# A change to a kernel

A Trainium2 kernel in raw Bass. Each change is traced through the code before it is run; then its result is given, and at the end why.

## The inputs

From the reference program:

~~~python
kernel_name = 'mk_conv_preact_d2_conv_nhwc768_r2_1bedc6'
~~~

The reference program's inputs, by name, type and shape:

~~~text
x: float32 [2, 48, 48, 384]
L0_conv_registers: float32 [16, 384]
L0_conv_qkv_w: float32 [1152, 384]
L0_conv_qkv_b: float32 [1152]
L0_conv_out_w: float32 [384, 384]
L0_conv_out_b: float32 [384]
L1_conv_router_w: float32 [4, 384]
L1_conv_router_b: float32 [4]
L1_conv_fc1_w: float32 [4, 96, 384]
L1_conv_fc1_b: float32 [4, 96]
L1_conv_fc2_w: float32 [4, 384, 96]
L1_conv_fc2_b: float32 [4, 384]
~~~

## The kernel

This version passes the check below. Parts that the changes do not touch are left out, as marked.

~~~python
import concourse.bass as bass
import concourse.mybir as mybir
from contextlib import ExitStack
F32, F16 = mybir.dt.float32, mybir.dt.float16
ALU, ACT = mybir.AluOpType, mybir.ActivationFunctionType
AX = mybir.AxisListType.X
IMAGES, H, W, C = 2, 48, 48, 384
N = H * W
P = 128
KC = C // P
HEADS, DH = 4, 32
REGS = 16
WIN = 7
CT_ = 8
TILES = W // CT_
STRIPS = H // 8
SN = H * CT_
KW = CT_ + WIN - 1
X0 = [CT_ * s - 3 for s in range(TILES)]
PADW = W + WIN - 1
CHUNK = P
LEAD, TAIL = 3 * KW + REGS, 3 * KW
SLOTW = LEAD + STRIPS * CHUNK + TAIL
RUN = LEAD + CHUNK + TAIL
SROWS, TROWS = 120, 122
GROUPS, EPS = 32, 1e-5
WS = 16.0
SCORE = DH ** -0.5 / WS ** 2
BIG, MSCALE = 32768.0, 4096.0
EXPERTS, HID = 4, 96
STAGES = IMAGES * KC
TOK = N // P
SLABS = IMAGES * TILES
GN_STEPS = KC * STRIPS
# ... lines 35 to 37 left out
def slot(s):
    return s % 4
def build(nc, x, wqkv, wo, fc1, fc2, rw, regs, qkb, bv, ob, fb1, fb2, rb, qtab, ktab, gmat, ident16, tri, pick, out):
    ctx = ExitStack()
    with ctx:
        sb = lambda name, shape, dt=F32: ctx.enter_context(nc.sbuf_tensor(name, shape, dt))
        sem = lambda name: ctx.enter_context(nc.semaphore(name))
        X = sb("X", [P, IMAGES * KC * N])
        XH = sb("XH", [P, 2 * KC * N], F16)
        QS = sb("QS", [P, HEADS, N], F16)
        KB = sb("KB", [P, HEADS, 4, SLOTW], F16)
        WQ = sb("WQ", [P, KC, 2, KC, C], F16)
        WO = sb("WO", [P, 2, KC, C], F16)
        OS = sb("OS", [P, 2, N], F16)
        VR = sb("VR", [P, 2, STRIPS, P])
        PT = sb("PT", [P, 3, HEADS * 14 * CT_])
        KT = sb("KT", [P, 3, 2, TILES, CHUNK], F16)
        KU = sb("KU", [P, 2, 2, 8, PADW], F16)
        QT = sb("QT", [P, 2, 2, SN], F16)
# ... lines 57 to 61 left out
        G = sb("G", [P, KC, C])
        WR = sb("WR", [P, KC, C])
        ID16 = sb("ID16", [P, P], F16)
        ONE = sb("ONE", [P, DH])
        RR = sb("RR", [P, KC * REGS])
        RG = sb("RG", [P, 2, KC, REGS], F16)
        KR = sb("KR", [P, 2, KC, REGS], F16)
        VRG = sb("VRG", [REGS, C])
        MX = sb("MX", [P, 2, 3, HEADS])
        MXH = sb("MXH", [P, 2, 3, 2 * HEADS], F16)
        MT = sb("MT", [2 * HEADS, 2, SN], F16)
        ST6 = sb("ST6", [P, KC, TILES, 6])
        RC = sb("RC", [P, SN // DH])
        BVH = sb("BVH", [P, 2, KC], F16)
        SM = sb("SM", [P, 64])
        ps = ctx.enter_context(nc.psum_tensor("ps", [P, 8, 512], F32))
# ... lines 78 to 86 left out
        raw_g = [WR[:, :, :].rearrange("p k n -> p (k n)"),
                 VR[:, :, :, :].rearrange("p a b n -> p (a b n)")[:, 0:KC * C], osf[:, 0:KC * C]]
        raw_o = osf[:, KC * C:2 * KC * C]
        wq_part = lambda g, part: WQ[:, g, part, :, :].rearrange("p k n -> p (k n)")
        XH2 = KB[:, :, :, :].rearrange("p h s n -> p (h s n)")[:, 0:2 * KC * N]
# ... lines 92 to 95 left out
        PICK = extra[:, 64 + C:64 + 2 * C]
# ... lines 97 to 102 left out
        qf = QS[:, :, :].rearrange("p h n -> p (h n)")
# ... lines 104 to 116 left out
        ptf = PT[:, :, :].rearrange("p a n -> p (a n)").bitcast(F16)
        vrf = VR[:, :, :, :].rearrange("p a b n -> p (a b n)").bitcast(F16)
        CT = [q16[:, 0:N], vrf[:, 0:N]]
        CS = [q16[:, N:N + TOK * 96].rearrange("p (t n) -> p t n", t=TOK), ptf[:, 0:TOK * 96].rearrange("p (t n) -> p t n", t=TOK)]
        qscr = nc.dram_tensor("qscr", [2, P, N], F16, kind="Internal").ap()
        kscr = nc.dram_tensor("kscr", [2, P, TILES, STRIPS, CHUNK], F16, kind="Internal").ap()
        vscr = nc.dram_tensor("vscr", [H, PADW, P], F32, kind="Internal").ap()
# ... lines 124 to 126 left out
        tile_rows = lambda ap: ap.rearrange("p (s r) -> p s r", s=TILES)
# ... lines 128 to 137 left out
        def tmp_block(n, k):
            return GT_[:, k, :].rearrange("p (s r) -> p s r", s=TILES) if n < 2 else GT_[:, k, :]
        def pool_lows(n, blk):
            return sum(STRIPS * len(POOL_K[i]) for i in range(n)) + blk * len(POOL_K[n])
        def dve_lows(n, blk):
            return n * GN_STEPS + blk * KC - pool_lows(n, blk)
        def wait(eng, what, count):
            if count > 0:
                eng.wait_ge(what, count)
        names = """r_in c_in g_in i_in wo_in t_in whi wlo wohi wolo rhi rlo b16 zeros vpad bvhi bvlo bv_mm obx pads ones kr_mm kr_hi kr_lo vr_mm vr_sb krg
            gn_st gn_mm gn_var gn_sd gn_par gn_hi gn_t gn_lo_p gn_lo_v ob_add
            k_mm k_hi k_lo q_mm q_hi q_lo v_mm v_sb o_mm op_done s_mm mx mxh t_mm t_ev st_mm exd pv sumt rinv norm os_hi os_lo
            vreg_in chain f_in fhi flo b2_in b2z b2s moe_in lg_mm ex_in ex_out comb csz ct_mm ct_sb
            h_mm cb_mm ge hf hh hl y_mm y_done y_out""".split()
# ... lines 152 to 158 stand in the diff
        def kb_count(gi, s):
            if s in (2, 3):
                return 48 * (gi + 1)
            return 128 * gi + (64 if s < 2 else 128)
        K_BANK = (4, 6, 2, 3, 5, 7)
        V_BANK = (2, 3, 2, 3, 2, 3)
        Q_BANK = lambda s: 2 + s % 2
        OP_BANK = lambda gi, s, j: (6, 5, 7)[j] if gi < STAGES - 1 or s % 2 == 0 else (2, 3, 4)[j]
        ST_BANK = lambda n: 2 + n % 2
# ... lines 168 to 174 stand in the diff
            return bass.AP(flat.tensor, flat.offset, [list(flat.ap[0]), [CT_, TILES], [PADW, 8], [1, KW]])
        block = ctx.enter_context(nc.Block())
        @block.sync
        def _(sp):
            sp.dma_start(raw_g[0], wqkv[:, 0, :]).then_inc(w_in[0], 16)
            for c in range(KC):
                sp.dma_start(xs(0, c, 0, N), x[0, :, c, :]).then_inc(x_in[0][c], 16)
            for g in (1, 2):
                sp.dma_start(raw_g[g], wqkv[:, g, :]).then_inc(w_in[g], 16)
            sp.dma_start(raw_o, wo).then_inc(s_["wo_in"], 16)
            sp.dma_start(QS[96:120, :, :], qtab.unsqueeze(1).broadcast_to([24, HEADS, N])).then_inc(s_["t_in"], 16)
            for i in range(4):
                sp.dma_start(KB[96:TROWS, :, i, :], ktab[1].unsqueeze(1).broadcast_to([26, HEADS, SLOTW])).then_inc(s_["t_in"], 16)
            for c in range(KC):
                sp.dma_start(xs(1, c, 0, N), x[1, :, c, :]).then_inc(x_in[1][c], 16)
            def keys_out(gi, a):
                wait(sp, s_["k_lo"], 6 * gi + a + 1)
                wait(sp, s_["krg"], 3 * gi + 3)
                for part in range(2):
                    sp.dma_start(kscr[part, :, :, a, :], KT[:, a % 3, part, :, :]).then_inc(kw_out[a % 3], 16)
            def keys_in(gi, s):
                if s in (0, 1, 4, 5):
                    kind = {0: 0, 1: 1, 4: 1, 5: 2}[s]
                    sp.dma_start(KB[112:120, :, slot(s), :], ktab[kind, 16:24].unsqueeze(1).broadcast_to([8, HEADS, SLOTW])
                                 ).then_inc(kb_in[slot(s)], 16)
                for j, part in enumerate((0, 1, 0)):
                    sp.dma_start(KB[DH * j:DH * (j + 1), :, slot(s), LEAD:LEAD + STRIPS * CHUNK],
                                 kscr[part, :, s, :, :].rearrange("(h d) a n -> d h (a n)", d=DH)).then_inc(kb_in[slot(s)], 16)
            def queries_in(gi, s):
                wait(sp, q_out[s % 2], 48 * gi + 16 * (s // 2 + 1))
                for j, part in enumerate((0, 0, 1)):
                    sp.dma_start(QS[DH * j:DH * (j + 1), :, s * SN:(s + 1) * SN],
                                 qscr[part].rearrange("(h d) n -> d h n", d=DH)[:, :, s * SN:(s + 1) * SN]).then_inc(qs_in[s], 16)
            def values_in(gi, s):
                for t in {s, min(s + 1, TILES - 1)}:
                    wait(sp, v_out[t % 2], 144 * gi + 48 * (t // 2 + 1))
                wait(sp, s_["pv"], 36 * gi + 6 * (s - 1))
# ... lines 212 to 218 stand in the diff
                for i in range(3):
                    wait(sp, kw_out[i], 64 * gi + 64)
                if gi == 0:
                    wait(sp, s_["t_in"], 16 * 5)
                wait(sp, s_["st_mm"], 36 * gi)
                for s in range(4):
                    keys_in(gi, s)
# ... lines 226 to 230 left out
                if gi == 4:
                    sp.dma_start(wr_flat, fc1).then_inc(s_["f_in"], 16)
                if gi == STAGES - 1:
                    for i in range(2):
                        wait(sp, v_out[i], 144 * STAGES)
                    for src, dst in ((fc2, f2raw), (rw, rwraw)):
                        sp.dma_start(dst, src).then_inc(s_["f_in"], 16)
                    for j in range(3):
                        sp.dma_start(b2raw[DH * j:DH * j + EXPERTS, :], fb2).then_inc(s_["b2_in"], 16)
                    sp.dma_start(PICK[0:96, :], pick).then_inc(s_["moe_in"], 16)
                for s in range(4):
                    if s < 2:
                        wait(sp, s_["st_mm"], 36 * gi + 6 * (s + 1))
                        keys_in(gi, s + 4)
                    values_in(gi, s + 2)
            wait(sp, s_["st_mm"], 36 * STAGES)
            sp.dma_start(TRI.rearrange("p i j -> p (i j)"), tri).then_inc(s_["moe_in"], 16)
            for m in range(SLABS):
                wait(sp, s_["y_done"], KC * (m + 1))
                img, a = divmod(m, TILES)
                xi = X[:, img * KC * N:(img + 1) * KC * N].rearrange("p (k n) -> p k n", k=KC)
                sp.dma_start(out[img, :, :, a * SN:(a + 1) * SN], xi[:, :, a * SN:(a + 1) * SN]).then_inc(s_["y_out"], 16)
            sp.wait_ge(s_["y_out"], 16 * SLABS)
        @block.gpsimd
        def _(pool):
# ... lines 256 to 259 left out
            pool.dma_start(ID16[:, :], ident16).then_inc(s_["i_in"], 16)
# ... lines 261 to 263 left out
            for side in (0, W + 3):
                pool.dma_start(vscr[:, side:side + 3, :], SUMT[0:H, :]).then_inc(s_["vpad"], 16)
            nc.gpsimd.memset(KU[:, :, :, :, 0:3], 0.0).then_inc(s_["pads"], 1)
            nc.gpsimd.memset(KU[:, :, :, :, W + 3:PADW], 0.0).then_inc(s_["pads"], 1)
            nc.gpsimd.memset(KB[0:96, :, :, 0:LEAD], 0.0).then_inc(s_["pads"], 1)
            nc.gpsimd.memset(KB[0:96, :, :, SLOTW - TAIL:SLOTW], 0.0).then_inc(s_["pads"], 1)
# ... lines 270 to 274 left out
            def register_keys(gi):
                wait(pool, s_["kr_lo"], min(gi, 2) + 1)
                for i in range(3):
                    wait(pool, kw_out[i], 64 * gi)
                    for part in range(2):
                        last = nc.gpsimd.tensor_copy(KT[:, i, part, :, CHUNK - REGS:CHUNK],
                                                     KR[:, part, gi % KC, :].unsqueeze(1).broadcast_to([P, TILES, REGS]))
                    last.then_inc(s_["krg"], 1)
            def queries_out(gi, s):
                wait(pool, s_["q_lo"], 6 * gi + s + 1)
                pool.dma_start(qscr.rearrange("a p n -> p a n")[:, :, s * SN:(s + 1) * SN], QT[:, s % 2, :, :]).then_inc(q_out[s % 2], 16)
            def values_out(gi, s):
                wait(pool, s_["v_sb"], 6 * gi + s + 1)
                wait(pool, s_["pv"], 36 * gi)
                for b in range(KC):
                    pool.dma_start(vscr[16 * b:16 * b + 16, CT_ * s + 3:CT_ * s + 3 + CT_, :], VT[:, s % 2, b, :]).then_inc(v_out[s % 2], 16)
            def register_values(gi):
                wait(pool, s_["vr_sb"], min(gi, 2) + 1)
                wait(pool, s_["pv"], 36 * gi)
# ... lines 294 to 296 left out
                for i in range(2):
                    pool.dma_start(VR[P - REGS:P, i, :, :], VRG[:, g * P:(g + 1) * P].unsqueeze(1).broadcast_to([REGS, STRIPS, P])
                                   ).then_inc(s_["vreg_in"], 16)
            def maxima_in(gi, s):
                wait(pool, s_["t_ev"], 6 * gi + s + 1)
                for part in range(2):
                    pool.dma_start(QS[SROWS + part:SROWS + part + 1, :, s * SN:(s + 1) * SN],
                                   MT[part * HEADS:(part + 1) * HEADS, s % 2, :]).then_inc(m_in[s % 2], 16)
            def low_output(gi, s):
                wait(pool, s_["os_hi"], 6 * gi + s + 1)
                nc.gpsimd.tensor_tensor(OS[:, 1, s * SN:(s + 1) * SN], ON[:, s % 2, :], OS[:, 0, s * SN:(s + 1) * SN], ALU.subtract
                                        ).then_inc(s_["os_lo"], 1)
# ... lines 309 to 314 left out
            for gi in range(STAGES):
                if gi == 0:
                    for blk in range(STRIPS):
# ... lines 318 to 323 left out
                for s in range(TILES):
                    queries_out(gi, s)
                for s in range(TILES):
                    values_out(gi, s)
                    if s == 1:
                        register_values(gi)
                    if s in (1, 3):
                        maxima_in(gi, s // 2)
# ... lines 332 to 339 stand in the diff
                            k = a // 2
                            if k in POOL_K[n]:
                                low_half(n, s, k)
                        if gi in (0, 3) and a % 2 == 0:
                            add_bias(gi // KC, a // 2, s)
                low_output(gi, TILES - 1)
            def hidden_low(m):
                for k in range(KC):
                    unit = m * KC + k
                    wait(pool, s_["hf"], unit + 1)
                    wait(pool, s_["hh"], unit + 1)
                    nc.gpsimd.tensor_tensor(HW[:, m % 2, 1, k, :], HF[:, unit % 2, :], HW[:, m % 2, 0, k, :], ALU.subtract).then_inc(s_["hl"], 1)
            wait(pool, s_["v_mm"], 6 * STAGES)
            nc.gpsimd.memset(B2, 0.0).then_inc(s_["b2z"], 1)
            wait(pool, s_["pv"], 36 * STAGES)
# ... lines 355 to 363 left out
        def _(dve):
            V = nc.vector
# ... lines 366 to 372 left out
            def aggregate():
                for c in range(KC):
                    last = V.bn_aggr(mv[:, c, :], ST6[:, c, :, :].rearrange("p s e -> p (s e)"))
                link(last)
                link(V.tensor_tensor(cols["sq"], mv[:, :, 0], mv[:, :, 0], ALU.mult))
                V.tensor_tensor(mv[:, :, 1], mv[:, :, 1], cols["sq"], ALU.add).then_inc(s_["gn_st"], 1)
            def parameters(n, bank):
                wait(dve, s_["gn_mm"], n + 1)
                link(V.tensor_copy(cols["gs"], ps[:, bank, 0:2 * KC]))
# ... lines 382 to 415 left out
            def register_low(g):
                wait(dve, s_["kr_hi"], g + 1)
                V.scalar_tensor_tensor(out=KR[:, 1, g, :], in0=ps[:, 0, 0:REGS], scalar=cols["qkb16"][:, KC + g:KC + g + 1],
                                       in1=KR[:, 0, g, :], op0=ALU.add, op1=ALU.subtract).then_inc(s_["kr_lo"], 1)
            def keys_low(gi, a):
                g = gi % KC
                wait(dve, s_["k_hi"], 6 * gi + a + 1)
                link(V.scalar_tensor_tensor(out=KU[:, a % 2, 1, :, 3:3 + W], in0=ps[:, K_BANK[a], 0:SN].rearrange("p (r c) -> p r c", c=W),
# ... lines 424 to 428 left out
                for part in range(2):
                    last = V.tensor_copy(KT[:, a % 3, part, :, 0:8 * KW].rearrange("p s (r c) -> p s r c", c=KW), windows(a, part))
                last.then_inc(s_["k_lo"], 1)
            def queries_low(gi, s):
                g = gi % KC
                wait(dve, s_["q_hi"], 6 * gi + s + 1)
                V.scalar_tensor_tensor(out=QT[:, s % 2, 1, :], in0=ps[:, Q_BANK(s), 0:SN], scalar=cols["qkb16"][:, g:g + 1],
                                       in1=QT[:, s % 2, 0, :], op0=ALU.add, op1=ALU.subtract).then_inc(s_["q_lo"], 1)
            def projected(gi, s):
# ... lines 438 to 440 left out
                for j in range(KC):
                    wait(dve, s_["o_mm"], 18 * gi + KC * s + j + 1)
                    xj = xs(img, j, s * SN, SN)
                    V.scalar_tensor_tensor(out=xj, in0=ps[:, OP_BANK(gi, s, j), 0:SN], scalar=1 / WS, in1=xj,
                                           op0=ALU.mult, op1=ALU.add).then_inc(s_["op_done"], 1)
            def maximum(gi, s, i):
                wait(dve, s_["s_mm"], 36 * gi + 6 * s + i + 1)
                t, pair = divmod(i, 2)
                V.tensor_reduce(out=MX[:, s % 2, t, 2 * pair:2 * pair + 2], in_=ps[:, S_BANK(s, i), 0:2 * RUN].rearrange("p (h n) -> p h n", h=2),
                                op=ALU.max, axis=AX).then_inc(s_["mx"], 1)
            def split_maxima(gi, s):
                wait(dve, s_["mx"], 36 * gi + 6 * s + 6)
                wait(dve, s_["t_mm"], 6 * gi + s - 1)
# ... lines 454 to 464 stand in the diff
                wait(dve, x_in[0][c], 16)
                for j in range(TILES):
                    last = block_statistics(0, c, j)
            link(last)
            aggregate()
            wait(dve, s_["r_in"], 16)
# ... lines 471 to 478 left out
            for gi in range(STAGES):
# ... lines 480 to 482 left out
                for a in range(STRIPS):
# ... lines 484 to 495 left out
                if gi == 0:
                    keys_low(0, STRIPS - 1)
                for s in range(TILES):
# ... lines 499 to 508 left out
                    if gi == 0 and s == 5:
                        wait(dve, s_["bv_mm"], 1)
                        V.scalar_tensor_tensor(out=cols["obx"], in0=ps[:, 1, 0:KC], scalar=1 / WS, in1=cols["ob"],
# ... lines 512 to 514 left out
                if gi:
                    projected(gi - 1, TILES - 1)
                if gi in (2, 5):
                    parameters(gi // KC + 1, 0)
                for s in range(3):
                    for i in range(6):
                        maximum(gi, s, i)
                    split_maxima(gi, s)
# ... lines 523 to 533 stand in the diff
                                normalised(n, s, a // 2)
                            elif a // 2 not in POOL_K[n]:
                                low_half(n, s, a // 2)
                        if gi in (1, 4) and s in (0, 4, 5):
                            j = {0: 0, 4: 2, 5: 4}[s] + a // 3
                            if gi == 1 and s == 0 and a < 3:
                                wait(dve, x_in[1][a], 16)
                            last = block_statistics(1 if gi == 1 else 0, a % 3, j)
                    if gi == 4 and s == 5:
                        moe_weights_low(1, wr_flat, W1)
                    if gi == 5 and s == 3:
                        moe_weights_low(2, f2raw, W2)
                        moe_weights_low(3, rwraw, RWs)
# ... lines 547 to 552 stand in the diff
                bank = 0 if img == 0 else 5
                bc = lambda ap: ap.unsqueeze(2).broadcast_to([P, TOK, EXPERTS])
                lg = ps[:, bank, 0:TOK * 2 * EXPERTS].rearrange("p (t b e) -> p t b e", b=2, e=EXPERTS)
                link(V.scalar_tensor_tensor(out=LG, in0=lg[:, :, 1, :], scalar=1 / WS,
                                            in1=cols["rb"].unsqueeze(1).broadcast_to([P, TOK, EXPERTS]), op0=ALU.mult, op1=ALU.add))
                link(V.scalar_tensor_tensor(out=LG, in0=lg[:, :, 0, :], scalar=1 / WS, in1=LG, op0=ALU.mult, op1=ALU.add))
                link(V.reduce_max(M1, LG, AX))
                V.tensor_tensor(EX, LG, bc(M1), ALU.subtract).then_inc(s_["ex_in"], 1)
                pair = [P, TOK, EXPERTS, EXPERTS]
                lj, li = LG.unsqueeze(2).broadcast_to(pair), LG.unsqueeze(3).broadcast_to(pair)
                V.tensor_tensor(GTR, lj, li, ALU.is_gt)
                link(V.tensor_tensor(EQ, lj, li, ALU.is_equal))
                link(V.tensor_tensor(EQ, EQ, TRI.unsqueeze(1).broadcast_to(pair), ALU.mult))
# ... lines 566 to 579 left out
            def weigh(m):
                wait(dve, s_["cb_mm"], m + 1)
                for k in range(KC):
                    unit = m * KC + k
                    wait(dve, s_["ge"], unit + 1)
                    wait(dve, s_["hl"], unit - 1)
                    V.tensor_tensor(HF[:, unit % 2, :], ps[:, 2 + k, 0:SN], GE[:, unit % 2, :], ALU.mult).then_inc(s_["hf"], 1)
            def result(m):
                img, a = divmod(m, TILES)
                for j in range(KC):
# ... lines 590 to 592 left out
                    V.scalar_tensor_tensor(out=xj, in0=ps[:, 6 + y % 2, 0:SN], scalar=1 / WS, in1=xj,
# ... lines 594 to 602 left out
            for s in range(2, TILES):
                projected(STAGES - 1, s)
            for m in range(SLABS):
# ... lines 606 to 608 left out
                if m < 2:
                    for i in range(9 * m, 9 * m + 9):
                        last = block_statistics(1, i // 6, i % 6)
                if m == 1:
                    link(last)
# ... lines 614 to 627 left out
        def _(act):
            A = nc.scalar.activation
            def deviation(n):
                wait(act, s_["gn_var"], n + 1)
                A(cols["sd"], cols["var"], ACT.Sqrt).then_inc(s_["gn_sd"], 1)
            def normalised(n, blk, k):
# ... lines 634 to 639 left out
                A(xh_block(n, blk, 0, k), x_block(n, blk, k), ACT.Identity, bias=cols["nb"][:, k:k + 1],
                  scale=cols["rstd"][:, k:k + 1]).then_inc(s_["gn_hi"], 1)
            def weights_high(g):
                wait(act, w_in[g], 16)
                A(wq_part(g, 0), raw_g[g], ACT.Copy, scale=WS).then_inc(s_["whi"], 1)
            def registers_high(g):
# ... lines 646 to 648 left out
                A(KR[:, 0, g, :], ps[:, 0, 0:REGS], ACT.Identity, bias=cols["qkb16"][:, KC + g:KC + g + 1]).then_inc(s_["kr_hi"], 1)
                wait(act, s_["vr_mm"], g + 1)
                A(VRG[:, g * P:(g + 1) * P], ps[0:REGS, 1, 0:P], ACT.Copy, scale=1 / WS).then_inc(s_["vr_sb"], 1)
            def keys_high(gi, a):
                g = gi % KC
                wait(act, s_["k_mm"], 6 * gi + a + 1)
                wait(act, s_["k_lo"], 6 * gi + a - 1)
                A(KU[:, a % 2, 0, :, 3:3 + W], ps[:, K_BANK[a], 0:SN].rearrange("p (r c) -> p r c", c=W), ACT.Identity,
                  bias=cols["qkb16"][:, KC + g:KC + g + 1]).then_inc(s_["k_hi"], 1)
            def queries_high(gi, s):
# ... lines 659 to 664 stand in the diff
                wait(act, v_out[s % 2], 144 * gi + 48 * (s // 2))
                A(VT[:, s % 2, :, :].rearrange("p b n -> p (b n)"), ps[:, V_BANK[s], 0:SN], ACT.Copy, scale=1 / WS).then_inc(s_["v_sb"], 1)
# ... lines 667 to 679 stand in the diff
                A(OS[:, 0, s * SN:(s + 1) * SN], ON[:, s % 2, :], ACT.Copy).then_inc(s_["os_hi"], 1)
            wait(act, s_["c_in"], 16 * 5)
            A(cols["warm"], cols["ob"][:, 0:1], ACT.Square)
            wait(act, s_["r_in"], 16)
            A(RG[:, 0, :, :].rearrange("p k n -> p (k n)"), RR[:, :], ACT.Copy).then_inc(s_["rhi"], 1)
            weights_high(0)
            deviation(0)
            for gi in range(STAGES):
                if 0 < gi < KC:
                    registers_high(gi)
                for a in range(STRIPS):
# ... lines 691 to 699 left out
                if gi == 0:
                    keys_high(0, STRIPS - 1)
                for s in range(TILES):
# ... lines 703 to 705 left out
                    if gi == 0 and s == 3:
                        wait(act, s_["wo_in"], 16)
                        A(WO[:, 0, :, :].rearrange("p k n -> p (k n)"), raw_o, ACT.Copy, scale=WS).then_inc(s_["wohi"], 1)
                        A(BVH[:, 0, :], cols["bv"], ACT.Copy).then_inc(s_["bvhi"], 1)
                if gi in (2, 5):
                    deviation(gi // KC + 1)
                    A(cols["warm"], cols["ob"][:, 0:1], ACT.Exp)
                for s in range(TILES):
                    values_out(gi, s)
                    if s in (1, 3):
                        maxima_out(gi, s // 2)
                n = {2: 1, 5: 2}.get(gi)
# ... lines 718 to 726 stand in the diff
                        if gi == 4 and s == 4 and a == 0:
                            wait(act, s_["f_in"], 16)
                            A(W1.rearrange("p s k n -> p s (k n)")[:, 0], wr_flat, ACT.Copy, scale=WS).then_inc(s_["fhi"], 1)
                        if gi == 5 and s == 2 and a == 5:
                            wait(act, s_["f_in"], 48)
                            A(W2.rearrange("p s k n -> p s (k n)")[:, 0], f2raw, ACT.Copy, scale=WS).then_inc(s_["fhi"], 1)
                            A(RWs.rearrange("p s k n -> p s (k n)")[:, 0], rwraw, ACT.Copy, scale=WS).then_inc(s_["fhi"], 1)
                output_high(gi, TILES - 1)
            wait(act, s_["b2z"], 1)
            wait(act, s_["b2_in"], 48)
            for j in range(3):
                last = A(B2[DH * j:DH * j + EXPERTS, :], b2raw[DH * j:DH * j + EXPERTS, :], ACT.Copy, scale=WS)
            last.then_inc(s_["b2s"], 1)
            def router(img):
                wait(act, s_["ex_in"], img + 1)
                A(EX, EX, ACT.Exp).then_inc(s_["ex_out"], 1)
            def combine_out(img):
                wait(act, s_["ct_mm"], img + 1)
                for q in range(3):
                    last = nc.scalar.copy(CT[img][0:96, q * 2 * SN:(q + 1) * 2 * SN], ct_bank(q))
                last.then_inc(s_["ct_sb"], 1)
            def hidden(m):
                for k in range(KC):
                    unit = m * KC + k
                    wait(act, s_["h_mm"], unit + 1)
                    wait(act, s_["hf"], unit - 1)
                    A(GE[:, unit % 2, :], ps[:, unit % 2, 0:SN], ACT.Gelu, bias=cols["fb1"][:, k:k + 1], scale=1 / WS).then_inc(s_["ge"], 1)
                wait(act, s_["y_mm"], KC * (m - 1))
                for k in range(KC):
                    unit = m * KC + k
                    wait(act, s_["hf"], unit + 1)
                    nc.scalar.copy(HW[:, m % 2, 0, k, :], HF[:, unit % 2, :]).then_inc(s_["hh"], 1)
            router(0)
            A(cols["warm"], cols["ob"][:, 0:1], ACT.Gelu)
# ... lines 761 to 774 left out
        def _(pe):
            mm = nc.tensor.matmul
            def split_product(bank, lhsT, rhs, steps=KC, finish=True):
                for k in range(steps):
                    for n, (a, b) in enumerate(((0, 0), (0, 1), (1, 0))):
                        last = mm(bank, lhsT(a, k), rhs(b, k), start=(k == 0 and n == 0),
                                  stop=(finish and k == steps - 1 and n == 2))
                return last
            def group_means(n, bank):
                wait(pe, s_["gn_st"], n + 1)
                for j in range(KC):
                    for k in range(KC):
                        last = mm(ps[:, bank, 2 * j:2 * j + 2], G[:, k, j * P:(j + 1) * P], mv[:, k, :], start=(k == 0), stop=(k == KC - 1))
                last.then_inc(s_["gn_mm"], 1)
            def registers(g):
# ... lines 790 to 792 left out
                wait(pe, s_["mx"], 36 * g)
                wait(pe, s_["t_ev"], 6 * g)
                split_product(ps[:, 0, 0:REGS], lambda a, k: WQ[:, g, a, k, P:2 * P], lambda b, k: RG[:, b, k, :]).then_inc(s_["kr_mm"], 1)
                split_product(ps[0:REGS, 1, 0:P], lambda a, k: RG[:, a, k, :], lambda b, k: WQ[:, g, b, k, 2 * P:3 * P]
                              ).then_inc(s_["vr_mm"], 1)
            def value_bias():
# ... lines 799 to 801 left out
                for j in range(KC):
                    last = split_product(ps[:, 1, j:j + 1], lambda a, k: WO[:, a, k, j * P:(j + 1) * P], lambda b, k: BVH[:, b, k:k + 1])
                last.then_inc(s_["bv_mm"], 1)
            def keys(gi, a):
# ... lines 806 to 812 left out
                rows = lambda b, k: XH[:, (b * KC + k) * N:(b * KC + k + 1) * N].rearrange("p (s r c) -> p r s c", s=TILES, c=CT_)[:, 8 * a:8 * a + 8]
                split_product(ps[:, K_BANK[a], 0:SN], lambda q, k: WQ[:, gi % KC, q, k, P:2 * P], rows).then_inc(s_["k_mm"], 1)
            def queries(gi, s):
# ... lines 816 to 819 left out
                split_product(ps[:, Q_BANK(s), 0:SN], lambda a, k: WQ[:, gi % KC, a, k, 0:P], lambda b, k: xh1(b, k, s * SN, SN)
                              ).then_inc(s_["q_mm"], 1)
            def project_out(gi, s):
# ... lines 823 to 827 left out
                wait(pe, s_["os_lo"], 6 * gi + s + 1)
                for j in range(KC):
# ... lines 830 to 832 left out
                    split_product(ps[:, OP_BANK(gi, s, j), 0:SN], lambda a, k: WO[:, a, gi % KC, j * P:(j + 1) * P],
                                  lambda b, k: OS[:, b, s * SN:(s + 1) * SN], steps=1).then_inc(s_["o_mm"], 1)
            def values(gi, s, b):
                if b == 0:
                    if s < 2:
                        wait(pe, s_["q_lo"], 6 * gi + 5 + s)
                    else:
                        wait(pe, s_["v_sb"], 6 * gi + s - 1)
                last = split_product(ps[:, V_BANK[s], P * b:P * (b + 1)], lambda a, k: xh1(a, k, s * SN + b * P, P),
                                     lambda q, k: WQ[:, gi % KC, q, k, 2 * P:3 * P])
                if b == KC - 1:
                    last.then_inc(s_["v_mm"], 1)
            def scores(gi, s, i):
# ... lines 846 to 852 stand in the diff
                    wait(pe, s_["k_lo"], 6 * gi + 6)
                    wait(pe, s_["op_done"], 18 * gi - max(0, 5 - i))
# ... lines 855 to 861 stand in the diff
                    for j in range(4):
                        a, q0 = 2 * t + j // 2, s * SN + 128 * t + 32 * j
                        last = mm(ps[32 * j:32 * j + 32, S_BANK(s, i), hh * RUN:(hh + 1) * RUN], QS[0:SROWS, h, q0:q0 + 32],
                                  KB[0:SROWS, h, slot(s), CHUNK * a:CHUNK * a + RUN], start=True, stop=True)
# ... lines 866 to 874 stand in the diff
                if n < 2:
                    wait(pe, s_["v_sb"], 6 * gi + n + 5)
                else:
                    wait(pe, s_["exd"], 36 * gi + n - 1)
                if a == 0:
                    wait(pe, m_in[s % 2], 96 * gi + 32 * (s // 2 + 1))
# ... lines 881 to 896 stand in the diff
                        wait(pe, s_["norm"], 6 * gi + s - 1)
                q0, q1 = query_rows(a)
                w = CT_ * (q1 - q0)
# ... lines 900 to 906 stand in the diff
            group_means(0, 7)
            for gi in range(STAGES):
                if gi < KC:
                    registers(gi)
                if gi == 0:
                    wait(pe, s_["gn_par"], 1)
                for a in range(STRIPS):
                    keys(gi, a)
                if gi in (2, 5):
                    wait(pe, s_["kr_lo"], KC)
                    wait(pe, s_["mx"], 36 * gi)
                    group_means(gi // KC + 1, 0)
                for s in range(TILES):
# ... lines 920 to 924 left out
                if gi:
                    project_out(gi - 1, TILES - 1)
# ... lines 927 to 936 left out
                    wait(pe, s_["gn_par"], gi // KC + 2)
                for s in range(TILES):
                    if s % 2 == 0:
                        if s:
                            maxima_turned(gi, s // 2 - 1)
                        for i in range(6):
                            scores(gi, s // 2, i)
# ... lines 944 to 958 stand in the diff
                xh, bank = (xh1, 0) if img == 0 else (xh2, 5)
                for q in range(3):
                    for t in range(6):
                        at = (6 * q + t) * (2 * EXPERTS)
                        n0 = (6 * q + t) * P
                        for k in range(KC):
                            mm(ps[:, bank, at:at + 2 * EXPERTS], xh(0, k, n0, P), RWs[:, :, k, :], start=(k == 0), stop=False)
                            last = mm(ps[:, bank, at:at + EXPERTS], xh(1, k, n0, P), RWs[:, 0, k, :], start=False, stop=(k == KC - 1))
                    last.then_inc(s_["lg_mm"], 1)
            def combine(img):
                wait(pe, s_["comb"], img + 1)
                for t in range(TOK):
                    last = nc.tensor.transpose(ct_bank(t // 6)[:, t % 6 * P:(t % 6 + 1) * P], CS[img][:, t, :], ID16[:, :])
                last.then_inc(s_["ct_mm"], 1)
            def hidden(m):
                img, a = divmod(m, TILES)
                xh = xh1 if img == 0 else xh2
                for k_ in range(KC):
                    unit = m * KC + k_
                    wait(pe, s_["ge"], unit - 1)
                    split_product(ps[:, unit % 2, 0:SN], lambda q, k: W1[:, q, k, k_ * P:(k_ + 1) * P], lambda b, k: xh(b, k, a * SN, SN)
                                  ).then_inc(s_["h_mm"], 1)
                    if k_ == 0:
# ... lines 982 to 986 left out
                        for j in range(KC):
                            last = mm(ps[:, 2 + j, 0:SN], PICK[0:96, j * P:(j + 1) * P], CT[img][0:96, a * SN:(a + 1) * SN], start=True, stop=True)
                        last.then_inc(s_["cb_mm"], 1)
            def result(m):
                img, a = divmod(m, TILES)
                wait(pe, s_["hl"], KC * (m + 1))
                wait(pe, s_["hh"], KC * (m + 1))
                for j in range(KC):
                    y = m * KC + j
                    bank = ps[:, 6 + y % 2, 0:SN]
                    wait(pe, s_["y_done"], y - 1)
                    split_product(bank, lambda q, k: W2[:, q, k, j * P:(j + 1) * P], lambda b, k: HW[:, m % 2, b, k, :], finish=False)
                    mm(bank, B2[0:96, j * P:(j + 1) * P], CT[img][0:96, a * SN:(a + 1) * SN], start=False, stop=True).then_inc(s_["y_mm"], 1)
            wait(pe, s_["flo"], 3)
            wait(pe, s_["gn_lo_p"], pool_lows(2, STRIPS))
            wait(pe, s_["gn_lo_v"], dve_lows(2, STRIPS))
            wait(pe, s_["mx"], 36 * STAGES)
            logits(0)
            for s in range(TILES):
# ... lines 1006 to 1009 left out
            for m in range(SLABS):
# ... lines 1011 to 1013 left out
                if m == 4:
                    wait(pe, s_["gn_par"], 4)
                    wait(pe, s_["gn_lo_p"], pool_lows(3, STRIPS))
                    wait(pe, s_["gn_lo_v"], dve_lows(3, STRIPS))
# ... lines 1018 to 1025 left out
def query_table():
    import numpy as np
    out = np.zeros((24, TILES, H, CT_), np.float16)
    for r in range(H):
        out[r % 16, :, r, :] = BIG
    for c in range(CT_):
        out[16 + c, :, :, c] = BIG
    return out.reshape(24, N)
def key_tables():
# ... lines 1035 to 1039 left out
    for a in range(STRIPS):
        at = LEAD + CHUNK * a
        for q in range(max(0, 8 * a - 8), min(H, 8 * a + 16)):
            for r in range(8):
                if first(q, H) <= 8 * a + r < first(q, H) + WIN:
                    out[:, q % 16, at + KW * r:at + KW * (r + 1)] = 0
            if q // 8 == a:
                out[:, q % 16, at + 8 * KW:at + CHUNK] = 0
        for kind, s in enumerate((0, 2, TILES - 1)):
            for c in range(CT_):
                f = first(CT_ * s + c, W)
                for i in range(KW):
                    if f <= X0[s] + i < f + WIN:
                        out[kind, 16 + c, at + i:at + 8 * KW:KW] = 0
                out[kind, 16 + c, at + 8 * KW:at + CHUNK] = 0
    return out
def kernel(x, L0_conv_registers, L0_conv_qkv_w, L0_conv_qkv_b, L0_conv_out_w, L0_conv_out_b, L1_conv_router_w,
# ... lines 1057 to 1069 left out
    xc = x.reshape(IMAGES, H, TILES, CT_, KC, P).transpose(0, 5, 4, 2, 1, 3).reshape(IMAGES, P, KC, N)
# ... lines 1071 to 1097 left out
    return np.ascontiguousarray(
        y.reshape(IMAGES, P, KC, TILES, H, CT_).transpose(0, 4, 3, 5, 2, 1).reshape(IMAGES, H, W, C))
~~~

## The check

Each version is built for the chip and then run in the instruction-level simulator with its race detector on. The run must end, and the outputs must be finite and agree with the reference within bounds. A version can fail by a data race, a semaphore race, a deadlock, NaN or inf, wrong values, a read of memory that it has not written, or a refusal by the build. The simulator fills memory that was never written with NaN and refuses most reads of bytes that still belong to an earlier tile.

## Change 1, to the kernel above

~~~diff
--- before.py
+++ after.py
@@ -152,7 +152,8 @@
         s_ = {n: sem(n) for n in names}
         x_in = [[sem(f"x_in{i}{c}") for c in range(KC)] for i in range(IMAGES)]
         w_in = [sem(f"w_in{g}") for g in range(KC)]
-        q_out, v_out, vr_in, m_in = ([sem(f"{n}{i}") for i in (0, 1)] for n in ("q_out", "v_out", "vr_in", "m_in"))
+        q_out, v_out, m_in = ([sem(f"{n}{i}") for i in (0, 1)] for n in ("q_out", "v_out", "m_in"))
+        vr_in = [[sem(f"vr_in{i}{j}") for j in (0, 1)] for i in (0, 1)]
         kw_out = [sem(f"kw_out{i}") for i in range(3)]
         kb_in = [sem(f"kb_in{i}") for i in range(4)]
         qs_in = [sem(f"qs_in{i}") for i in range(TILES)]
@@ -168,7 +169,19 @@
         O_BANK = lambda s: 4 + s % 2
         SUM_BANK = lambda s: 6 + s % 2
         S_BANK = lambda s, i: (0, 1, 4, 6, 5, 7)[i] if s < 3 else i % 2
-        T_BANK = 0
+        PTS = [PT[:, i, :] for i in range(3)] + [QT[:, :, :, :].rearrange("p a b n -> p (a b n)").bitcast(F32)[:, 0:HEADS * 14 * CT_]]
+        def turned_bank(s, t):
+            if s < 2:
+                return ps[0:2 * HEADS, 0, 64 * t:64 * t + 64].bitcast(F16)
+            return ps[32 * t:32 * t + 2 * HEADS, 2, 448:512].bitcast(F16)
+        def score_units(s, pair):
+            if s == 0:
+                return [(3, pair)]
+            if s == 1:
+                return [[(3, 3), (3, 4)], [(3, 5)], []][pair]
+            if s in (2, 3) and pair < 2:
+                return [(s + 2, 3 * pair + i) for i in range(3)]
+            return []
         ct_bank = lambda q: ps[0:96, 2 + q, 0:SN].bitcast(F16)
         def windows(a, part):
             flat = KU[:, a % 2, part, :, :].rearrange("p r c -> p (r c)")
@@ -212,7 +225,7 @@
                 if gi == 0 and s == 0:
                     wait(sp, s_["vpad"], 32)
                 for a in range(STRIPS):
-                    sp.dma_start(VR[0:8 * KW, s % 2, a, :], vscr[8 * a:8 * a + 8, CT_ * s:CT_ * s + KW, :]).then_inc(vr_in[s % 2], 16)
+                    sp.dma_start(VR[0:8 * KW, s % 2, a, :], vscr[8 * a:8 * a + 8, CT_ * s:CT_ * s + KW, :]).then_inc(vr_in[s % 2][a // 3], 16)
             for gi in range(STAGES):
                 for a in range(STRIPS):
                     keys_out(gi, a)
@@ -332,8 +345,10 @@
                 n = {2: 1, 5: 2}.get(gi)
                 for s in range(TILES):
                     for a in range(STRIPS):
-                        if a == 1 and s in (0, 2, 3, 4):
-                            maxima_in(gi, s + 1 if s else 2)
+                        if a == 1 and s == 0:
+                            maxima_in(gi, 2)
+                        if a == 5 and s in (1, 2, 3):
+                            maxima_in(gi, s + 2)
                         if a == 5 and s:
                             low_output(gi, s - 1)
                         if n and a % 2 == 1:
@@ -454,11 +469,12 @@
                 link(V.tensor_scalar(MXH[:, s % 2, :, 0:HEADS], MX[:, s % 2, :, :], -1 / MSCALE, None, ALU.mult))
                 V.scalar_tensor_tensor(out=MXH[:, s % 2, :, HEADS:2 * HEADS], in0=MX[:, s % 2, :, :], scalar=-1 / MSCALE,
                                        in1=MXH[:, s % 2, :, 0:HEADS], op0=ALU.mult, op1=ALU.subtract).then_inc(s_["mxh"], 1)
-            def normalise(gi, s):
+            def reciprocals(gi, s):
                 wait(dve, s_["pv"], 36 * gi + 6 * (s + 1))
-                wait(dve, s_["os_lo"], 6 * gi + s - 1)
                 link(V.transpose(SUMT[:, :], ps[:, SUM_BANK(s), 0:SN]))
                 link(V.reciprocal(RC[:, :], SUMT[:, :].rearrange("p (b n) -> p b n", n=DH)[:, :, 0]))
+            def normalise(gi, s):
+                wait(dve, s_["os_lo"], 6 * gi + s - 1)
                 link(V.transpose(RINV[:, :].rearrange("p (b n) -> p b n", n=DH), RC[:, :].unsqueeze(2).broadcast_to([P, SN // DH, DH])))
                 V.tensor_tensor(ON[:, s % 2, :], ps[:, O_BANK(s), 0:SN], RINV[:, :], ALU.mult).then_inc(s_["norm"], 1)
             for c in range(KC):
@@ -523,11 +539,14 @@
                 n = {2: 1, 5: 2}.get(gi)
                 for s in range(TILES):
                     for a in range(STRIPS):
-                        if s in (1, 2, 3):
-                            maximum(gi, s + 2, a)
-                        if a == 5 and s in (1, 2, 3):
+                        if a % 2 == 0:
+                            for unit in score_units(s, a // 2):
+                                maximum(gi, *unit)
+                        if a == 1 and s:
+                            reciprocals(gi, s - 1)
+                        if a == 2 and s in (1, 2, 3):
                             split_maxima(gi, s + 2)
-                        if a == 2 and s:
+                        if a == 3 and s:
                             normalise(gi, s - 1)
                         if n:
                             if a % 2 == 0:
@@ -547,6 +566,7 @@
                 if gi in (1, 4):
                     link(last)
                     aggregate()
+                reciprocals(gi, TILES - 1)
                 normalise(gi, TILES - 1)
             def router(img):
                 wait(dve, s_["lg_mm"], (img + 1) * 3)
@@ -659,6 +679,7 @@
                 g = gi % KC
                 wait(act, s_["q_mm"], 6 * gi + s + 1)
                 wait(act, q_out[s % 2], 48 * gi + 16 * (s // 2))
+                wait(act, s_["pv"], 36 * gi)
                 A(QT[:, s % 2, 0, :], ps[:, Q_BANK(s), 0:SN], ACT.Identity, bias=cols["qkb16"][:, g:g + 1]).then_inc(s_["q_hi"], 1)
             def values_out(gi, s):
                 wait(act, s_["v_mm"], 6 * gi + s + 1)
@@ -667,13 +688,18 @@
             def maxima_out(gi, s):
                 wait(act, s_["t_mm"], 6 * gi + s + 1)
                 wait(act, m_in[s % 2], 96 * gi + 32 * (s // 2))
-                nc.scalar.copy(MT[:, s % 2, :], ps[0:2 * HEADS, T_BANK, 0:SN // 2].bitcast(F16)).then_inc(s_["t_ev"], 1)
+                for t in range(3):
+                    last = nc.scalar.copy(MT[:, s % 2, t * P:(t + 1) * P], turned_bank(s, t))
+                last.then_inc(s_["t_ev"], 1)
             def exps(gi, n):
                 q0, q1 = query_rows(n % 6)
                 w = HEADS * CT_ * (q1 - q0)
                 wait(act, s_["st_mm"], 36 * gi + n + 1)
-                wait(act, s_["pv"], 36 * gi + n - 2)
-                A(PT[:, n % 3, 0:w], ps[:, ST_BANK(n), 0:w], ACT.Exp, scale=SCORE).then_inc(s_["exd"], 1)
+                wait(act, s_["pv"], 36 * gi + n - 3)
+                if n == 3:
+                    for i in (0, 1):
+                        wait(act, q_out[i], 48 * (gi + 1))
+                A(PTS[n % 4][:, 0:w], ps[:, ST_BANK(n), 0:w], ACT.Exp, scale=SCORE).then_inc(s_["exd"], 1)
             def output_high(gi, s):
                 wait(act, s_["norm"], 6 * gi + s + 1)
                 wait(act, s_["o_mm"], 18 * gi)
@@ -718,9 +744,11 @@
                 for s in range(TILES):
                     for a in range(STRIPS):
                         exps(gi, 6 * s + a)
-                        if a == 0 and s in (0, 2, 3, 4):
-                            maxima_out(gi, s + 1 if s else 2)
-                        if a == 4 and s:
+                        if a == 1 and s == 0:
+                            maxima_out(gi, 2)
+                        if a == 5 and s in (1, 2, 3):
+                            maxima_out(gi, s + 2)
+                        if a == 5 and s:
                             output_high(gi, s - 1)
                         if n and a % 2 == 0:
                             normalised(n, s, a // 2)
@@ -846,7 +874,7 @@
                 if i == 0:
                     wait(pe, kb_in[slot(s)], kb_count(gi, s))
                     wait(pe, qs_in[s], 48 * (gi + 1))
-                if i == 0:
+                if i == 0 and s in (1, 2):
                     wait(pe, s_["t_ev"], 6 * gi + s)
                 if s == 0:
                     wait(pe, s_["mx"], 36 * gi)
@@ -855,7 +883,8 @@
                 elif s < 3:
                     wait(pe, s_["mx"], 36 * gi + 6 * (s - 1) + i + 1)
                 else:
-                    wait(pe, s_["mx"], 36 * gi + 6 * s + max(i - 1, 0))
+                    u = 6 * (s - 3) + i
+                    wait(pe, s_["mx"], 36 * gi + (13 + u if u < 2 else 17 + u))
                 t, pair = divmod(i, 2)
                 for hh in range(2):
                     h = 2 * pair + hh
@@ -866,9 +895,9 @@
                 last.then_inc(s_["s_mm"], 1)
             def maxima_turned(gi, s):
                 wait(pe, s_["mxh"], 6 * gi + s + 1)
-                bank = ps[0:2 * HEADS, T_BANK, 0:SN // 2].bitcast(F16)
+                wait(pe, s_["t_ev"], 6 * gi + s)
                 for t in range(3):
-                    last = nc.tensor.transpose(bank[:, t * P:(t + 1) * P], MXH[:, s % 2, t, :], ID16[:, :])
+                    last = nc.tensor.transpose(turned_bank(s, t), MXH[:, s % 2, t, :], ID16[:, :])
                 last.then_inc(s_["t_mm"], 1)
             def key_scores(gi, n):
                 s, a = divmod(n, 6)
@@ -881,16 +910,15 @@
                 q0, q1 = query_rows(a)
                 w = CT_ * (q1 - q0)
                 for h in range(HEADS):
-                    for j in range(4):
-                        k0 = LEAD + CHUNK * a + 32 * j
-                        last = mm(ps[32 * j:32 * j + 32, ST_BANK(n), h * w:(h + 1) * w], KB[0:TROWS, h, slot(s), k0:k0 + 32],
-                                  QS[0:TROWS, h, s * SN + CT_ * q0:s * SN + CT_ * q1], start=True, stop=True)
+                    last = mm(ps[:, ST_BANK(n), h * w:(h + 1) * w], KB[0:TROWS, h, slot(s), LEAD + CHUNK * a:LEAD + CHUNK * (a + 1)],
+                              QS[0:TROWS, h, s * SN + CT_ * q0:s * SN + CT_ * q1], start=True, stop=True)
                 last.then_inc(s_["st_mm"], 1)
             def weighted(gi, n):
                 s, a = divmod(n, 6)
                 wait(pe, s_["exd"], 36 * gi + n + 1)
+                if a % 3 == 0:
+                    wait(pe, vr_in[s % 2][a // 3], 144 * gi + 48 * (s // 2 + 1))
                 if a == 0:
-                    wait(pe, vr_in[s % 2], 288 * gi + 96 * (s // 2 + 1))
                     wait(pe, s_["vreg_in"], 32 * (gi + 1))
                     wait(pe, s_["mx"], 36 * gi + 18)
                     if s >= 2:
@@ -900,7 +928,7 @@
                 for bank, sums in ((O_BANK(s), False), (SUM_BANK(s), True)):
                     for h in range(HEADS):
                         lhsT = ONE[:, :] if sums else VR[:, s % 2, a, DH * h:DH * (h + 1)]
-                        last = mm(ps[DH * h:DH * (h + 1), bank, CT_ * q0:CT_ * q1], lhsT, PT[:, n % 3, h * w:(h + 1) * w],
+                        last = mm(ps[DH * h:DH * (h + 1), bank, CT_ * q0:CT_ * q1], lhsT, PTS[n % 4][:, h * w:(h + 1) * w],
                                   start=(a == 0), stop=(a == STRIPS - 1), skip_group_check=True)
                 last.then_inc(s_["pv"], 1)
             wait(pe, s_["g_in"], 16)
@@ -944,15 +972,23 @@
                     for b in range(KC):
                         values(gi, s, b)
                 for s in range(TILES):
-                    for a in range(STRIPS):
-                        n = 6 * s + a
+                    for pair in range(STRIPS // 2):
+                        n = 6 * s + 2 * pair
                         key_scores(gi, n)
-                        if a == 0 and s in (0, 2, 3, 4):
-                            maxima_turned(gi, s + 1 if s else 2)
-                        if s in (1, 2, 3):
-                            scores(gi, s + 2, a)
-                        if n >= 2:
+                        key_scores(gi, n + 1)
+                        units = score_units(s, pair)
+                        for unit in units[0:2]:
+                            scores(gi, *unit)
+                        if n:
                             weighted(gi, n - 2)
+                        for unit in units[2:]:
+                            scores(gi, *unit)
+                        if n:
+                            weighted(gi, n - 1)
+                        if pair == 2 and s in (1, 2, 3):
+                            maxima_turned(gi, s + 2)
+                        if pair == 0 and s == 0:
+                            maxima_turned(gi, 2)
                 weighted(gi, 34)
                 weighted(gi, 35)
             def logits(img):
~~~

### Trace

1. The hunks in order.
- `vr_in` becomes four semaphores, one per slot and half.
- New `PTS` (a fourth exp buffer aliasing `QT` as fp32), `turned_bank` (bank 0 for s<2, bank 2 columns 448:512 otherwise), `score_units`.
- SP `values_in` increments `vr_in[s % 2][a // 3]`.
- Pool `maxima_in` moves later.
- DVE `normalise` splits into `reciprocals` and `normalise`; `maximum` and `split_maxima` are rescheduled.
- ACT `queries_high` waits on `pv`; `maxima_out` makes three copies; `exps` uses four buffers, waits `pv >= n - 3` and `q_out`; the ACT loop is moved.
- PE `scores` changes its `t_ev` and `mx` waits; `maxima_turned` waits on `t_ev`; `key_scores` issues one 128-partition matmul per head; `weighted` splits the `vr_in` wait; the loop runs in pairs.

2. `vr_in` counts. Each half gets 3 DMAs × 16 = 48 per tile and 3 tiles per slot, so 144 per stage, matching `144 * gi + 48 * (s // 2 + 1)`. For s=2 the refill waits `pv >= 6`, after both waits of s=0 were passed. Consistent.

3. `PTS[3]`. `QT` holds 2·2·384 fp16 = 768 fp32; the slice takes 448. `exps` n=3 waits `q_out[i] >= 48 * (gi + 1)`, all three reads per slot. The next stage's `queries_high` waits `pv >= 36 * gi`, and `queries_low` follows it through `q_hi`. `exps(n)` reuses the buffer of n-4, whose `weighted` raises `pv` to n-3. Closed by that wait.

4. `score_units` order: (3,0),(3,1),(3,2) at s=0; (3,3),(3,4),(3,5) at s=1; (4,0..5) at s=2; (5,0..5) at s=3. PE and DVE walk the same list in sequence, so `s_mm` counts match. The `mx` wait: u=0 needs 13, which is maximum(2,0) on bank 0; u=1 needs 14, maximum(2,1) on bank 1; u≥2 needs 17+u, the maximum of unit u-2 in the same bank. Right. `split_maxima(3)` at s=1, a=2 follows maximum(3,5) and needs 24; for s=2 it needs 30, reached at a=2.

5. The removed `t_ev` wait for s≥3 on bank 0. `maxima_turned(0)` and `(1)` write bank 0; scores(3,0) writes it later. `key_scores(gi, 0)` precedes it and waits `m_in[0] >= 32`, covering `maxima_out(0)`. For `maxima_out(1)`: scores(2,0) waits `t_ev >= 2` earlier on PE. Closed.

6. Deadlock check on the main loop. PE at s=1 pair 2 runs `maxima_turned(3)`, needing `mxh` 4 (DVE s=1, a=2, which needs `pv >= 6` via `reciprocals(0)`; `weighted(5)` is issued in s=1 pair 0) and `t_ev >= 3` (ACT s=0, a=1). `key_scores(12)` needs `m_in[0] >= 64`, from `maxima_in(2)` at pool s=0. `key_scores(18)` needs `maxima_in(3)` at pool s=1, a=5, after ACT `maxima_out(3)` following `exps(11)`; available. `weighted(12)` needs `norm >= 1`, DVE s=1, a=3. No cycle.

7. Bank 2 is now shared by `turned_bank(s>=2)` and `ST_BANK(n) = 2 + n % 2`. The width is `HEADS * CT_ * (q1 - q0)`; `query_rows` is left out, but the buffer size 4·14·8 = 448 bounds it, so bytes 448:512 are disjoint from the scores. The Trainium skill's page "PSUM — Partial Sum Buffer" states that two engines in one bank and quadrant collide even on different columns, so PSUM must be guarded by bank × quadrant, not by address. `turned_bank` uses quadrants 0, 1, 2; the `key_scores` matmul writes all four.

8. First trip, gi=0, s=0, pair 0. PE issues `key_scores(0)` (bank 2), `key_scores(1)` (bank 3), `scores(3,0)`, then `maxima_turned(0, 2)`, transposing into `ps[32t:32t+8, 2, 448:512]`. ACT `exps(0)` reads `ps[:, 2, 0:w]` once `st_mm >= 1`. Is the transpose ordered after `exps(0)`? Its waits are `mxh >= 3` and `t_ev >= 2`. `mxh` 3 comes from `split_maxima(2)` before the main loop; `t_ev` 2 comes from `maxima_out(1)` before any `exps`. `scores(3,0)` waits on `kb_in`, `qs_in`, `mx >= 13`, none tied to `exd`. With n=0, `if n:` skips `weighted` and its `exd` wait. `key_scores(1)` waits `v_sb` and not `exd`. So the TensorE write into bank 2 can overlap the ScalarE read of bank 2 in the same quadrants.

9. The next neighbour. PE then issues `key_scores(2)`, writing bank 2 after `exd >= 1`. ACT runs `exps(0)`, `exps(1)`, then `maxima_out(2)`, reading bank 2 columns 448:512 after `t_mm >= 3`. `key_scores(2)` does not wait on `t_ev`, and `maxima_out` does not wait on `st_mm`. `exd >= 1` is met before `exps(1)` even starts, so the four matmuls of `key_scores(2)` and the three copies run without order between them in bank 2.

10. Later trips. s=1 pair 2: `key_scores(10)`, `key_scores(11)`, `weighted(8)`, `weighted(9)` (waits `exd >= 10`, meaning `exps(9)` done), then `maxima_turned(3)` into bank 2 while `exps(10)` may be reading bank 2. Next `key_scores(12)` waits `exd >= 11` and writes bank 2 while ACT runs `exps(11)` and `maxima_out(3)`. The same pattern repeats at s=2 (n=16, 18) and s=3 (n=22, 24), in every stage up to gi=5.

11. Accumulation bits. The transposes clear bank 2's bits, but every `key_scores` matmul uses `start=True, stop=True`, so nothing accumulates there. Data at 448:512 stays, since a start clears bits and not data. Values are unaffected.

12. Operand legality. Transpose outputs start at partitions 0, 32, 64, with 8 partitions and 128 fp16 each, 4-byte aligned and even. ACT copies from partition 32 or 64 into `MT[0:8]`, one input each. The new matmul has lhsT 122×128 and w ≤ 112 columns, inside one bank. All within the stated limits.

13. `reciprocals` writes `SUMT` and `RC` without the `os_lo` wait; that wait protects `ON`, written only in `normalise`, which keeps it. `SUMT` and `RC` are reused on DVE through `link`. `SUM_BANK(s)` is rewritten at s+2 after `norm`, which follows both halves.

14. Weighing. Counts, buffers and waits in steps 2 to 6 and 13 close. Steps 8 to 10 show TensorE and ScalarE touching bank 2 in the same quadrants with no semaphore between them, first the transpose of `maxima_turned(0, 2)` against `exps(0)`. The missing order exists on every schedule. The bytes are disjoint, so a check by address alone would let it pass; a check by bank and quadrant reports it. The forecast is a PSUM bank conflict in the first stage.

Verdict before the run: it fails with a data race (chance of passing: 30 in 100).

### Result

The version failed with a data race.

~~~text
PsumBankConflict: PSUM bank conflict (core 0): PE WRITE(ps) and the earlier Activation READ(ps) both use PSUM bank 2, partitions 0-31, and nothing orders them: the earlier instruction is Activation instruction #53 and engine PE is only synchronized with Activation instructions through #52.
Prior Instruction I-4010 : ACT Activation wait:S[st_mm]>=1 out=[dt.float32@PT_set:[[1344, 128], [1, 352]]] in=[dt.float32@ps_set+1024:[[4096, 128], [1, 352]], 0, 0.0006905339660024879, 0] func=ActivationFunctionType.Exp  update:S[exd]++1
Current Instruction I-6096 :  PE Matmult wait:S[t_ev]>=2 out=[dt.float16@ps_set+2944:[[8192, 8], [1, 128]]] in=[dt.float16@ID16_set:[[128, 128], [1, 128]], dt.float16@MXH_set:[[48, 128], [1, 8]]] start_tensor_calc=True stop_tensor_calc=True is_transpose=True tile_size=(128, 32) tile_position=(0, 0) 
~~~

## Trying a fix

Step 8 found it: I-6096, the transpose of `maxima_turned(0, 2)`, waits `t_ev` >= 2, while I-4010, `exps(0)`, still reads bank 2. Steps 9 and 10 name the reverse pair. A repair needs an `exd` wait before these transposes and a `t_ev` wait before the next bank-2 `key_scores`.

~~~diff
--- before.py
+++ after.py
@@ -897,4 +897,6 @@
                 wait(pe, s_["mxh"], 6 * gi + s + 1)
                 wait(pe, s_["t_ev"], 6 * gi + s)
+                if s >= 2:
+                    wait(pe, s_["exd"], 36 * gi + (1 if s == 2 else 6 * s - 7))
                 for t in range(3):
                     last = nc.tensor.transpose(turned_bank(s, t), MXH[:, s % 2, t, :], ID16[:, :])
@@ -908,4 +910,6 @@
                 if a == 0:
                     wait(pe, m_in[s % 2], 96 * gi + 32 * (s // 2 + 1))
+                if n in (2, 12, 18, 24):
+                    wait(pe, s_["t_ev"], 6 * gi + (3 if n == 2 else s + 2))
                 q0, q1 = query_rows(a)
                 w = CT_ * (q1 - q0)
~~~

The transposes now follow `exps` 0, 10, 16 and 22, and `key_scores` 2, 12, 18 and 24 follow the copies of `maxima_out` 2 to 5. ACT reaches each copy using only score blocks already issued, so no cycle appears in the printed code. The remaining risk is a wait in left-out lines of `normalised`, or a fault hidden behind the first, for instance around the `QT` alias. Passing looks likely. Chance of passing: 80 in 100.

The patched version passed the check.

The run confirms that the first fault is gone and that no other shows in the simulator; the patched version was not run on a chip. The patch cures the fault: each bank-2 transpose now follows the last `exps` that read the bank, and the next even `key_scores` follows the copy. It gives up the overlap of those blocks in bank 2 and keeps the rest of the change. Neither of its two hunks was tested alone.

## Why change 1 failed

The rule, in the message and in the Trainium skill's "PSUM — Partial Sum Buffer": two engines may not use one bank and quadrant unordered, whatever the columns. That page reports an error status and wrong read data on trn2, so a run on the chip would end with that status, and mostly wrong read data, whenever the two accesses collide. Before the change `T_BANK = 0` kept the transposes and their copy out of the two banks of `ST_BANK`, so `exps` never read their bank, and the `t_ev` wait at `i == 0` held the next tile's `scores` in bank 0 until the copy was done.

The trace in hindsight. The forecast was right. Step 8 decided it and named the reported pair. Step 7's "bytes 448:512" are fp32 columns; the message gives the read as 352 columns wide. Step 1 is wrong that pool's `maxima_in` moves later: tile 2 stays at s=0, a=1, and tiles 3 to 5 move earlier, from a=1 of s=2, 3, 4 to a=5 of s=1, 2, 3. Step 7 rested on the left-out `query_rows` and said so; step 13's claim on `SUMT` and `RC` leaned on the left-out `link`. As step 14 expected, the check goes by bank and quadrant, not address. The further pairs of steps 9 and 10, `key_scores` against `maxima_out` and later transposes against `exps`, were not reported, since the first run stopped earlier; the patched version orders them with its `exd` and `t_ev` waits.

To carry over. When a small result is packed into spare columns of a PSUM bank already in use, list every other engine's access to that bank and quadrant and find the semaphore that orders each pair, on the first trip too, where a guard like `if n:` skips a wait. Disjoint columns give no protection.
